# A change to a kernel

A Trainium2 kernel in raw Bass. Each change is traced through the code before it is run; then its result is given, and at the end why.

## The inputs

From the reference program:

~~~python
kernel_name = 'mk_conv_preact_d1_conv_nhwc768_04c878'
_drawn_inputs = setup_inputs
def setup_inputs(seed: int = 0):
    np.random.seed(seed)
    _w = jnp.asarray
    def _rec_inputs():
        import jax
        import jax.numpy as jnp
        _gk = jax.random.key(seed)
        x = -0.0001538 + 1 * jax.random.normal(jax.random.fold_in(_gk, 1), (8, 32, 32, 768), jnp.float32)
        return x
    x = _rec_inputs()
    def _L0_conv_setup():
        import jax, jax.numpy as jnp
        import numpy as np
        NUM_HEADS = 12
        DIM = 768
        HEAD_DIM = DIM // NUM_HEADS
        SCALE = HEAD_DIM ** (-0.5)
        def _rot_half(t):
            d = t.shape[-1] // 2
            return jnp.concatenate([-t[..., d:], t[..., :d]], axis=-1)
        def _apply_rope_cat(t, rope):
            sin, cos = jnp.split(rope, 2, axis=-1)
            return t * cos + _rot_half(t) * sin
        key = jax.random.key(seed)
        ks = jax.random.split(key, 6)
        B, H, W = (8, 32, 32)
        x = jax.random.normal(ks[0], (B, H, W, DIM), dtype=jnp.float32)
        rope = jax.random.normal(ks[1], (H * W, 2 * HEAD_DIM), dtype=jnp.float32)
        qkv_w = jax.random.normal(ks[2], (DIM, 3 * DIM), dtype=jnp.float32) * DIM ** (-0.5)
        qkv_b = jax.random.normal(ks[3], (3 * DIM,), dtype=jnp.float32) * 0.02
        proj_w = jax.random.normal(ks[4], (DIM, DIM), dtype=jnp.float32) * DIM ** (-0.5)
        proj_b = jax.random.normal(ks[5], (DIM,), dtype=jnp.float32) * 0.02
        return {'x': x, 'rope': rope, 'qkv_w': qkv_w, 'qkv_b': qkv_b, 'proj_w': proj_w, 'proj_b': proj_b}
    _L0_conv_all = _L0_conv_setup()
    _L0_conv_in = {k: v for k, v in _L0_conv_all.items() if k in ('rope', 'qkv_w', 'qkv_b', 'proj_w', 'proj_b', )}
    del _L0_conv_all
    return {
        "x": x,
        "L0_conv_rope": _L0_conv_in["rope"],
        "L0_conv_qkv_w": _L0_conv_in["qkv_w"],
        "L0_conv_qkv_b": _L0_conv_in["qkv_b"],
        "L0_conv_proj_w": _L0_conv_in["proj_w"],
        "L0_conv_proj_b": _L0_conv_in["proj_b"],
    }
def setup_inputs(seed=0):
    import zlib
    import numpy as np
    out = dict(_drawn_inputs(seed))
    spreads = {}
    factors = {'L0_conv_proj_b': 2.98}
    for name, (base, spread) in spreads.items():
        noise = np.random.default_rng([zlib.crc32(name.encode()), seed]).standard_normal(out[name].shape)
        drawn = base * np.exp(spread * noise) if base else spread * noise
        out[name] = jnp.asarray(drawn.astype(out[name].dtype))
    for name, factor in factors.items():
        out[name] = (out[name] * factor).astype(out[name].dtype)
    return out
~~~

## The kernel

This version passes the check below. Parts that the changes do not touch are left out, as marked.

~~~python
from contextlib import ExitStack
import concourse.bass as bass
from concourse import mybir
B, N, C, H = 8, 1024, 768, 12
D = C // H
P = 128
CT = C // P
PAIRS = H // 2
GROUP = C // 32
GROUP_P = GROUP // CT
Q = 512
KT = N // P
STEPS = 2 * 2 * (KT // 2)
UNITS = 4
EPS = 1e-5
SCALE = float(D) ** -0.5
WSLOTS = PAIRS + 2
PROD = 3 * CT
MID, LAST, FINAL = "mid", "last", "final"
X_JOBS = [("tr", 1), ("q", 0), ("q", 1), ("k", 0), ("k", 1), ("v", 0), ("v", 1), ("tr", 0)]
X_FIRST = 7
V_PLAN = {8: [("v", 0, 5)], 9: [("v", 0, 5)], 10: [("v", 0, 5)], 11: [("v", 0, 3), ("v", 1, 2)],
          12: [("v", 1, 5)], 13: [("v", 1, 5)], 14: [("v", 1, 6)]}
X_PLAN = {
    MID: {0: [("q", 0, 9)], 1: [("q", 0, 9)], 2: [("q", 1, 9)], 3: [("q", 1, 9)],
          4: [("k", 0, 9)], 5: [("k", 0, 9)], 6: [("k", 1, 9)], 7: [("k", 1, 9)],
          **V_PLAN},
    LAST: {4: [("q", 0, 18)], 5: [("q", 1, 18)], 6: [("k", 0, 18)], 7: [("k", 1, 18)],
           **V_PLAN},
    FINAL: {},
}
EVAC = {
    MID: {1: ("q", 0), 3: ("q", 1), 5: ("k", 0), 7: ("k", 1), 11: ("v", 0), 14: ("v", 1)},
    LAST: {4: ("q", 0), 5: ("q", 1), 6: ("k", 0), 7: ("k", 1), 11: ("v", 0), 14: ("v", 1)},
    FINAL: {},
}
def mx(head, half, lo, hi, nxt=False):
    return [("max", head, half, i, nxt) for i in range(lo, hi)]
Y_PLAN = {
    0: (mx(0, 1, 0, 2), mx(0, 1, 2, 4)), 1: (mx(0, 1, 4, 6), mx(0, 1, 6, 8)),
    2: ([("row", 0, 1, False)], [("sum", -1)]),
    3: (mx(1, 0, 0, 2), mx(1, 0, 2, 3)), 4: (mx(1, 0, 3, 5), mx(1, 0, 5, 6)),
    5: (mx(1, 0, 6, 7), mx(1, 0, 7, 8)), 6: ([("row", 1, 0, False)], [("sum", 0)]),
    7: (mx(1, 1, 0, 1), mx(1, 1, 1, 3)), 8: (mx(1, 1, 3, 4), mx(1, 1, 4, 5)),
    9: (mx(1, 1, 5, 6), mx(1, 1, 6, 8)), 10: ([("row", 1, 1, False)], [("sum", 1)]),
    12: ([("sum", 2)], []),
    13: (mx(0, 0, 0, 2, True), mx(0, 0, 2, 4, True)),
    14: (mx(0, 0, 4, 6, True), mx(0, 0, 6, 8, True)),
    15: ([("row", 0, 0, True)], []),
}
Y_FIRST = 9
def y_plan(kind):
    keep = lambda jobs: [j for j in jobs if kind != FINAL or j[-1] is not True]
    return {s: (keep(a), keep(b)) for s, (a, b) in Y_PLAN.items()}
def y_index(kind):
    order = [j for s in sorted(Y_PLAN) for part in y_plan(kind)[s] for j in part]
    return {j: n for n, j in enumerate(order)}
Y_JOBS = len(y_index(MID))
Y_LAST = len(y_index(FINAL))
ROW_0 = y_index(MID)[("row", 0, 0, True)]
POOL_SETUP, DVE_SETUP = 6, 8
def ahead(eng, *values):
    for value in values:
        if not isinstance(value, int):
            eng.to_reg(value)
    return values
def each_iteration(eng, body):
    with eng.Fori(0, B - 1) as b:
        with eng.Fori(0, PAIRS - 1) as p:
            body(b * PAIRS + p, b, p, MID)
        body(b * PAIRS + (PAIRS - 1), b, PAIRS - 1, LAST)
    with eng.Fori(0, PAIRS - 1) as p:
        body(p + (B - 1) * PAIRS, B - 1, p, MID)
    body(B * PAIRS - 1, B - 1, PAIRS - 1, FINAL)
def phase1(nc, xT, wqkv, bqkv, ropeT, od, rd):
    fp32, f32r = mybir.dt.float32, mybir.dt.float32r
    ALU, ACT, AX = mybir.AluOpType, mybir.ActivationFunctionType, mybir.AxisListType
    x_v = xT.rearrange("b (p t) n -> b t p n", t=CT)
    w_v = wqkv.rearrange("s o (p t) n -> s o p (t n)", t=CT)
    with ExitStack() as ctx:
        def sb(name, shape, dt=fp32):
            return ctx.enter_context(nc.sbuf_tensor(name, shape, dt))
        def ps(name, shape):
            return ctx.enter_context(nc.psum_tensor(name, shape, fp32))
        def sem(name):
            return ctx.enter_context(nc.semaphore(name))
# ... lines 87 to 93 left out
        rot = sb("rot", [P, N])
        hi = {"q": sb("q_hi", [P, N], f32r), "k": sb("k_hi", [P, N], f32r)}
        lo = {"q": sb("q_lo", [P, N], f32r), "k": sb("k_lo", [P, N], f32r)}
        qa = [sb(f"qa{h}", [P, N], f32r) for h in range(2)]
        qb = [sb(f"qb{h}", [P, N], f32r) for h in range(2)]
# ... lines 99 to 157 left out
        gn_dve, gn_pe, gn_pool = sem("gn_dve"), sem("gn_pe"), sem("gn_pool")
        def x_count(it, job):
            return it * len(X_JOBS) + X_FIRST + X_JOBS.index(job) + 1
        def y_count(it, n):
            return it * Y_JOBS + Y_FIRST + n + 1
        def w_job(it, o):
            return it * 3 + {"k": 4, "v": 5, "q": 6}[o]
        def x_taken(it, job):
            return x_count(it, job) + 1
        def y_taken(it, n):
            return y_count(it, n) + 1
        W_BUF = {"q": 0, "k": 1, "v": 0}
        block = ctx.enter_context(nc.Block())
        @block.sync
        def _(sp):
            def load_w(job, slot, o):
                job, slot = ahead(sp, job, slot)
                if not (isinstance(job, int) and job == 0):
                    sp.wait_ge(wlo_done, job)
                sp.dma_start(w_raw[:], w_v[bass.ds(slot, 1), "qkv".index(o)]).then_inc(w_load, 16)
            def load_norm_tile(b, t):
                b, split = ahead(sp, b, b * CT + (t - 1))
                if t >= 2:
                    sp.wait_ge(xlo_done, split)
                sp.dma_start(xs[:, t % 2, :], x_v[bass.ds(b, 1), t]).then_inc(xn_load[t % 2], 16)
# ... lines 183 to 189 left out
            def spread(split, h):
                sp.wait_ge(qklo_done, split)
                part = slice(h * D, h * D + D)
                for dst, src in ((qa[h][0:D, :], hi["q"]), (qa[h][D:P, :], lo["q"]), (qb[h][0:D, :], hi["q"]),
                                 (ka[h][0:D, :], hi["k"]), (ka[h][D:P, :], hi["k"]), (kb[h][0:D, :], lo["k"])):
                    sp.dma_start(dst.bitcast(fp32), src[part, :].bitcast(fp32)).then_inc(set_load[h], 16)
            def sums_to_columns(it, h, taken):
                lo_rows, taken = ahead(sp, it * 4 + (3 if h == 0 else 1), taken)
                sp.wait_ge(lorow_done, lo_rows)
                sp.wait_ge(y_free, taken)
                sp.dma_start(cols[:, 0, :], rows[0:1, :]).then_inc(cols_load, 16)
                sp.dma_start(cols[:, 1, :], rows[D:D + 1, :]).then_inc(cols_load, 16)
# ... lines 202 to 211 left out
            def store_output(it, h):
                slot, outputs = ahead(sp, it + 1 if h == 0 else it, it * 2 + (3 if h == 0 else 2))
                sp.wait_ge(out_done, outputs)
                sp.dma_start(od[bass.ds(slot, 1), h * D:h * D + D, :],
                             recip_b[h * D:h * D + D, :]).then_inc(od_store, 16)
# ... lines 217 to 236 left out
            def body(it, b, p, kind):
                e = it + 1
                nxt = kind != FINAL
                Y = y_index(kind)
                norm = kind == LAST
                old, split = ahead(sp, it * STEPS + 1, it * 2 + 2)
                sp.wait_ge(st_done, old)
                spread(split, 1)
                if nxt:
                    if not (isinstance(b, int) and b == B - 1):
                        used, normed, nb = ahead(sp, it + CT, b * CT + CT, b + 1)
                        sp.wait_ge(xst_done, used)
                        sp.wait_ge(xlo_done, normed)
                        sp.dma_start(xs[:, 0, :], x_v[bass.ds(nb, 1), bass.ds(p, 1)]).then_inc(xst_load, 16)
                    if norm:
                        used, _ = ahead(sp, it + (CT + 1), w_job(it, "k"))
                        sp.wait_ge(xst_done, used)
                    load_w(w_job(it, "k"), (p + 1) % PAIRS if norm else p + 1, "k")
                if norm:
                    for t in range(CT):
                        load_norm_tile(b + 1, t)
                sums_to_columns(it, 1, y_taken(it, Y[("sum", -1)]))
                if nxt:
                    load_w(w_job(it, "v"), (p + 1) % PAIRS if norm else p + 1, "v")
                if kind == MID:
                    rotate(e, "q")
                spread_reciprocals(it, 1)
                store_output(it, 1)
                if kind == LAST:
                    rotate(e, "q")
                if nxt:
                    load_w(w_job(it, "q"), p + 2, "q")
                    rotate(e, "k")
                sums_to_columns(it, 0, y_taken(it, Y[("sum", 1)]))
                if nxt:
                    old, split = ahead(sp, it * STEPS + (STEPS // 2 + 1), e * 2 + 2)
                    sp.wait_ge(st_done, old)
                    spread(split, 0)
                spread_reciprocals(it, 0)
                store_output(it, 0)
# ... lines 277 to 283 left out
        def _(pool):
# ... lines 285 to 299 left out
            g.affine_select(out=gv, in_=gv, compare_op=ALU.is_ge, fill=0.0, base=GROUP_P - 1,
                            pattern=[[GROUP_P, P // GROUP_P], [0, GROUP_P]],
                            channel_multiplier=-1).then_inc(pool_setup, 1)
            def split_w(job, o, free):
                pool.wait_ge(whi_done, job + 1)
                if free is not None:
                    pool.wait_ge(x_done, free)
                g.tensor_tensor(w_lo[:, W_BUF[o], :], w_raw[:], w_hi[:, W_BUF[o], :],
                                ALU.subtract).then_inc(wlo_done, 1)
            def rope(e, o):
                pool.wait_ge(rot_load[o], e * 64 + 64)
                g.tensor_tensor(raw[o][:], raw[o][:], cos2[:], ALU.mult).then_inc(mul1_done, 1)
                g.tensor_tensor(rot[:], rot[:], sin2[:], ALU.mult).then_inc(mul_done, 1)
            def add_up(it, s, Y):
                u, r = divmod(s, 4)
                if r == 0:
                    return
                pool.wait_ge(hi_done, it * STEPS + s + 1)
                if r == 1:
                    pool.wait_ge(fold_done, it * 4 + u + 1)
                    g.tensor_tensor(acc[:], p_hi[:, 0], p_hi[:, 1], ALU.add).then_inc(acc_done, 1)
                else:
                    pool.wait_ge(acc_done, it * 12 + 3 * u + r + 2)
                    g.tensor_tensor(acc[:], acc[:], p_hi[:, r], ALU.add).then_inc(acc_done, 1)
                if r == 3:
                    pool.wait_ge(acc_done, it * 12 + 3 * u + 6)
                    pool.wait_ge(y_done, y_count(it, Y[("sum", u - 1)]))
                    g.tensor_tensor(acc_sum[:], acc[:, 0], acc[:, 1], ALU.add).then_inc(fold_done, 1)
            def normalise(it, h, folds=None):
                if h == 1:
                    pool.wait_ge(fold_done, folds)
                pool.wait_ge(rb_load, it * 32 + (32 if h == 0 else 16))
                pool.wait_ge(u_free, it * 4 + (3 if h == 0 else 1))
                part = slice(h * D, h * D + D)
                g.tensor_tensor(recip_b[part, :], numer[part, :], recip_b[part, :],
                                ALU.mult).then_inc(out_done, 1)
                if h == 1:
                    pool.wait_ge(out_done, it * 2 + 2)
            def group_rstd(b):
                pool.wait_ge(gn_dve, b * 5 + 5)
                g.tensor_tensor(rstd[:], gvar[:], minus_half[:], ALU.pow).then_inc(gn_pool, 1)
            group_rstd(0)
            split_w(0, "q", None)
            split_w(1, "k", None)
            split_w(2, "v", 2)
            rope(0, "q")
            rope(0, "k")
            split_w(3, "q", 6)
            def body(it, b, p, kind):
                Y = y_index(kind)
                nxt = kind != FINAL
                for s in range(STEPS):
                    if s == 0 and kind == LAST:
                        group_rstd(b + 1)
                    if s + 1 < STEPS:
                        add_up(it, s + 1, Y)
                    if nxt and s == 2:
                        split_w(w_job(it, "k"), "k", it * 8 + 4)
                    if nxt and s == (5 if kind == MID else 7):
                        rope(it + 1, "q")
                    if s == 6:
                        normalise(it, 1, it * 4 + 3)
                        if nxt:
                            split_w(w_job(it, "v"), "v", x_count(it, ("q", 1)))
                    if nxt and s == 9:
                        rope(it + 1, "k")
                    if s == 14:
                        normalise(it, 0)
                    if nxt and s == 15:
                        split_w(w_job(it, "q"), "q", x_count(it, ("v", 1)))
            each_iteration(pool, body)
            normalise(B * PAIRS, 1, B * PAIRS * 4 + 1)
        @block.scalar
        def _(act):
            a = nc.scalar
            def split_w(job, o, free):
                act.wait_ge(w_load, job * 16 + 16)
                if free is not None:
                    act.wait_ge(x_done, free)
                a.copy(w_hi[:, W_BUF[o], :], w_raw[:]).then_inc(whi_done, 1)
            def exps(it, s):
                u, r = divmod(s, 4)
                act.wait_ge(st_done, it * STEPS + s + 2)
                act.wait_ge(pv_done, it * STEPS + s + 1)
                act.wait_ge(acc_done, it * 12 + 3 * u + max(r, 1))
                a.activation(p_hi[:, r], st[:, s % 2], ACT.Exp, scale=SCALE).then_inc(hi_done, 1)
                a.activation(st[:, s % 2], st[:, s % 2], ACT.Exp, scale=SCALE).then_inc(exp_done, 1)
            def evacuate(e, count, o, half):
                act.wait_ge(bias_done, e + 1)
                if o != "v" and half == 0 and not (isinstance(e, int) and e == 0):
                    act.wait_ge(qklo_done, e * 2 + ("qk".index(o) - 1))
                act.wait_ge(x_done, count)
                n = "qkv".index(o)
                a.activation(raw[o][:, half * Q:half * Q + Q], bx[:], ACT.Identity,
                             bias=bias_now[:, n:n + 1]).then_inc(x_free, 1)
            def round_qk(e, o):
                n = "qk".index(o)
                act.wait_ge(add_done, e * 2 + n + 1)
                if not (isinstance(e, int) and e == 0):
                    act.wait_ge(set_load[1], e * 96)
                a.copy(hi[o][:], raw[o][:]).then_inc(qkhi_done, 1)
            def v_hi(e, h, count, free):
                act.wait_ge(x_done, count)
                if free is not None:
                    act.wait_ge(pv_done, free)
                a.copy(vs[h][:, :, D:2 * D], bx[:].rearrange("p (t d) -> p t d", d=D)).then_inc(vhi_done, 1)
            def minus_max_row(e, h, half, count):
                act.wait_ge(y_done, count)
                a.copy(qb[h][D:D + 1, half * Q:half * Q + Q], by[D:D + 1, :]).then_inc(y_free, 1)
            def hi_sum_row(it, u, count):
                act.wait_ge(y_done, count)
                if u == 0:
                    act.wait_ge(cols_load, it * 64 + 32)
                elif u == 2:
                    act.wait_ge(cols_load, it * 64 + 64)
                half = u % 2
                a.copy(rows[0:1, half * Q:half * Q + Q], by[0:1, :]).then_inc(y_free, 1)
            def unit_out(it, u):
                act.wait_ge(pv_done, it * STEPS + 4 * u + 8)
                act.wait_ge(u_free, it * 4 + u + 1)
                a.copy(t1[:], u1[D:P, :]).then_inc(t1_done, 1)
                if u == 0:
                    act.wait_ge(cols_load, it * 64 + 32)
                elif u == 2:
                    act.wait_ge(cols_load, it * 64 + 64)
                half = u % 2
                a.copy(rows[D:D + 1, half * Q:half * Q + Q], u2[D:D + 1, :]).then_inc(lorow_done, 1)
            def round_x(b, t):
                act.wait_ge(xnorm_done, b * CT + t + 1)
                a.copy(xn_hi[:, t, :], xs[:, t % 2, :]).then_inc(xhi_done, 1)
            act.wait_ge(consts_dma, 80)
            act.wait_ge(dve_setup, DVE_SETUP)
            act.wait_ge(pool_setup, POOL_SETUP)
            split_w(0, "q", None)
            for t in range(CT):
                round_x(0, t)
            split_w(1, "k", None)
            evacuate(0, 1, "q", 0)
            evacuate(0, 2, "q", 1)
            split_w(2, "v", 2)
            evacuate(0, 3, "k", 0)
            evacuate(0, 4, "k", 1)
            round_qk(0, "q")
            evacuate(0, 5, "v", 0)
            evacuate(0, 6, "v", 1)
            round_qk(0, "k")
            v_hi(0, 0, 7, None)
            split_w(3, "q", 6)
            minus_max_row(0, 0, 0, Y_FIRST)
            exps(0, 0)
            def body(it, b, p, kind):
                Y = y_index(kind)
                nxt = kind != FINAL
                e = it + 1
                for s in range(STEPS):
                    if s == 0:
                        v_hi(it, 1, x_count(it, ("tr", 1)), it * STEPS + 4)
                    if s < STEPS - 1:
                        exps(it, s + 1)
                    if kind == LAST and 1 <= s <= 3:
                        round_x(b + 1, 2 * (s - 1))
                        round_x(b + 1, 2 * (s - 1) + 1)
                    if s == 2:
                        minus_max_row(it, 0, 1, y_count(it, Y[("row", 0, 1, False)]))
                        hi_sum_row(it, -1, y_count(it, Y[("sum", -1)]))
                    if s == 6:
                        minus_max_row(it, 1, 0, y_count(it, Y[("row", 1, 0, False)]))
                        hi_sum_row(it, 0, y_count(it, Y[("sum", 0)]))
                    if s == 10:
                        minus_max_row(it, 1, 1, y_count(it, Y[("row", 1, 1, False)]))
                        hi_sum_row(it, 1, y_count(it, Y[("sum", 1)]))
                    if s == 12:
                        hi_sum_row(it, 2, y_count(it, Y[("sum", 2)]))
                    if nxt and s == 15:
                        minus_max_row(e, 0, 0, y_count(it, Y[("row", 0, 0, True)]))
                    if s % 4 == 3:
                        unit_out(it, s // 4)
                    if s in EVAC[kind]:
                        o, half = EVAC[kind][s]
                        evacuate(e, x_count(it, (o, half)), o, half)
                    if nxt and s == 2:
                        split_w(w_job(it, "k"), "k", it * 8 + 4)
                    if nxt and s == 6:
                        split_w(w_job(it, "v"), "v", x_count(it, ("q", 1)))
                    if nxt and s == (6 if kind == MID else 8):
                        round_qk(e, "q")
                    if nxt and s == 10:
                        round_qk(e, "k")
                    if nxt and s == 15:
                        exps(it, STEPS)
                        v_hi(e, 0, x_count(it, ("tr", 0)), it * STEPS + 12)
                        split_w(w_job(it, "q"), "q", x_count(it, ("v", 1)))
            each_iteration(act, body)
            hi_sum_row(B * PAIRS, -1, y_count(B * PAIRS - 1, Y_LAST))
        @block.vector
        def _(dve):
            v = nc.vector
            def tile_stats(n, k):
                dve.wait_ge(xst_load, n * 16 + 16)
                v.bn_stats(stats[:, bass.ds(k * 2, 1), :], xs[:, 0, 0:Q])
                v.bn_stats(stats[:, bass.ds(k * 2 + 1, 1), :], xs[:, 0, Q:N]).then_inc(xst_done, 1)
            def group_stats(b, n):
                dve.wait_ge(xst_done, n)
                v.memset(gdev[:], 0.0)
                v.bn_aggr(mv[:], stats[:].rearrange("p k s -> p (k s)")).then_inc(gn_dve, 1)
                dve.wait_ge(gn_pe, b * 2 + 1)
                v.tensor_copy(gmean[:], bx[:, 0:1]).then_inc(gn_dve, 1)
                dve.wait_ge(gn_dve, b * 5 + 2)
                v.tensor_tensor(gdev[:, 0:1], mv[:, 0:1], gmean[:], ALU.subtract).then_inc(gn_dve, 1)
                dve.wait_ge(gn_dve, b * 5 + 3)
                v.scalar_tensor_tensor(gdev[:, 1:2], gdev[:, 0:1], gdev[:, 0:1], mv[:, 1:2],
                                       ALU.mult, ALU.add).then_inc(gn_dve, 1)
                dve.wait_ge(gn_pe, b * 2 + 2)
                v.tensor_scalar(gvar[:], bx[:, 2:3], EPS, None, ALU.add).then_inc(gn_dve, 1)
                dve.wait_ge(gn_pool, b + 1)
            def norm_tile(b, t):
                dve.wait_ge(xn_load[t % 2], b * 48 + 16 * (t // 2) + 16)
                v.tensor_scalar(xs[:, t % 2, :], xs[:, t % 2, :], gmean[:], rstd[:],
                                ALU.subtract, ALU.mult).then_inc(xnorm_done, 1)
            def x_lo(b, t):
                dve.wait_ge(xhi_done, b * CT + t + 1)
                v.tensor_tensor(xn_lo[:, t, :], xs[:, t % 2, :], xn_hi[:, t, :],
                                ALU.subtract).then_inc(xlo_done, 1)
            def pair_bias(pair):
                v.tensor_copy(bias_now[:], bias[:, bass.ds(pair, 1), :]).then_inc(bias_done, 1)
            def p_low(it, s):
                dve.wait_ge(exp_done, it * STEPS + s + 1)
                dve.wait_ge(pv_done, it * STEPS + s + 3)
                v.tensor_tensor(p_lo[:, s % 2], st[:, s % 2], p_hi[:, s % 4],
                                ALU.subtract).then_inc(lo_done, 1)
            def rope_add(e, o):
                n = "qk".index(o)
                dve.wait_ge(mul1_done, e * 2 + n + 1)
                dve.wait_ge(mul_done, e * 2 + n + 1)
                v.tensor_tensor(raw[o][:], raw[o][:], rot[:], ALU.add).then_inc(add_done, 1)
            def qk_lo(e, o):
                n = "qk".index(o)
                dve.wait_ge(qkhi_done, e * 2 + n + 1)
                v.tensor_tensor(lo[o][:], raw[o][:], hi[o][:], ALU.subtract).then_inc(qklo_done, 1)
            def v_lo(e, h):
                dve.wait_ge(vhi_done, e * 2 + h + 1)
                v.tensor_tensor(vs[h][:, :, 0:D], bx[:].rearrange("p (t d) -> p t d", d=D),
                                vs[h][:, :, D:2 * D], ALU.subtract).then_inc(x_free, 1)
            def maximum(count, i):
                dve.wait_ge(y_done, count)
                v.tensor_reduce(maxes[:, i // 2, i % 2:i % 2 + 1], by[:], AX.X, ALU.max,
                                negate=True).then_inc(y_free, 1)
                if i == 7:
                    dve.wait_ge(y_free, count + 1)
                    v.tensor_tensor(neg_m[:], maxes[:, :, 0], maxes[:, :, 1], ALU.min).then_inc(negm_done, 1)
            def unit_sum(it, u):
                h, half = divmod(u, 2)
                dve.wait_ge(t1_done, it * 4 + u + 1)
                v.tensor_tensor(t1[:], u1[0:D, :], t1[:], ALU.add).then_inc(t2_done, 1)
                dve.wait_ge(t2_done, it * 4 + u + 1)
                if u == 0:
                    dve.wait_ge(out_done, it * 2 + 1)
                elif u == 2:
                    dve.wait_ge(out_done, it * 2 + 2)
                v.tensor_tensor(numer[h * D:h * D + D, half * Q:half * Q + Q], u2[0:D, :], t1[:],
                                ALU.add).then_inc(u_free, 1)
            def reciprocals(it, h):
                n = it * 2 + (2 if h == 0 else 1)
                dve.wait_ge(cols_load, it * 64 + (64 if h == 0 else 32))
                v.tensor_tensor(cols[:, 0, :], cols[:, 0, :], cols[:, 1, :], ALU.add).then_inc(colsum_done, 1)
                dve.wait_ge(colsum_done, n)
                v.reciprocal(cols_inv[:], cols[:, 0, :]).then_inc(recip_done, 1)
# ... lines 567 to 584 left out
            for t in range(CT):
                tile_stats(t, t)
            group_stats(0, CT)
            for t in range(CT):
                norm_tile(0, t)
                if t >= 1:
                    x_lo(0, t - 1)
            x_lo(0, CT - 1)
            rope_add(0, "q")
            qk_lo(0, "q")
            rope_add(0, "k")
            qk_lo(0, "k")
            v_lo(0, 0)
            for i in range(8):
                maximum(i + 1, i)
            p_low(0, 0)
            def body(it, b, p, kind):
                Y, plan = y_index(kind), y_plan(kind)
                nxt = kind != FINAL
                e = it + 1
                def maxima(jobs):
                    for j in jobs:
                        if j[0] == "max":
                            maximum(y_count(it, Y[j]), j[3])
                for s in range(STEPS):
                    before, after = plan.get(s, ([], []))
                    if s == 0:
                        v_lo(it, 1)
                        if nxt:
                            pair_bias(p + 1 if kind == MID else 0)
                        if kind == LAST:
                            tile_stats(it + CT, CT - 1)
                    maxima(before)
                    if s < STEPS - 1 or nxt:
                        p_low(it, s + 1)
                    maxima(after)
                    if kind == LAST and s == 0:
                        group_stats(b + 1, it + (CT + 1))
                    if kind == LAST and 1 <= s <= 3:
                        for t in (2 * s - 2, 2 * s - 1):
                            norm_tile(b + 1, t)
                        for t in (2 * s - 2, 2 * s - 1):
                            x_lo(b + 1, t)
                    if s == 4:
                        reciprocals(it, 1)
                    if nxt and s == (6 if kind == MID else 8):
                        rope_add(e, "q")
                        qk_lo(e, "q")
                    if kind == MID and s == 8 and not (isinstance(b, int) and b == B - 1):
                        tile_stats(it + CT, p)
                    if nxt and s == 10:
                        rope_add(e, "k")
                        qk_lo(e, "k")
                    if s == 12:
                        reciprocals(it, 0)
                    if s % 4 == 3:
                        unit_sum(it, s // 4)
                    if nxt and s == 15:
                        v_lo(e, 0)
            each_iteration(dve, body)
            reciprocals(B * PAIRS, 1)
        @block.tensor
        def _(pe):
            t_ = nc.tensor
            def project(e, o, half, first, last, xc, w):
                for i in range(first, last):
                    t, kind = divmod(i, 3)
                    if i == 0:
                        pe.wait_ge(x_free, xc)
                        pe.wait_ge(wlo_done, w + 1)
                    wt, xt = ((w_hi, xn_hi), (w_hi, xn_lo), (w_lo, xn_hi))[kind]
                    m = t_.matmul(bx[:], wt[:, W_BUF[o], t * P:t * P + P], xt[:, t, half * Q:half * Q + Q],
                                  start=i == 0, stop=i == PROD - 1)
                    if i == PROD - 1:
                        m.then_inc(x_done, 1)
            def transpose_v(h, xc):
                pe.wait_ge(x_free, xc)
                part = slice(h * D, h * D + D)
                t_.matmul(bx[:, 0:D], raw["v"][part, 0:P], ident[part, part], start=True, stop=True)
                for t in range(1, KT):
                    m = t_.transpose(bx[:, t * D:t * D + D], raw["v"][part, t * P:t * P + P], ident[part, part])
                m.then_inc(x_done, 1)
            def group_mean(b, xc):
                if xc is not None:
                    pe.wait_ge(x_free, xc)
                pe.wait_ge(gn_dve, b * 5 + 1)
                t_.matmul(bx[:, 0:1], group[:], mv[:, 0:1], start=True, stop=True).then_inc(gn_pe, 1)
                pe.wait_ge(gn_dve, b * 5 + 4)
                t_.matmul(bx[:, 2:3], group[:], gdev[:, 1:2], start=True, stop=True).then_inc(gn_pe, 1)
            def scores(it, s):
                h, half, kp = s // 8 % 2, s // 4 % 2, s % 4
                if s % 4 == 0:
                    pe.wait_ge(set_load[h], (it + s // STEPS) * 96 + 96)
                    if s % STEPS == 0:
                        pe.wait_ge(y_free, y_taken(it + s // STEPS - 1, ROW_0))
                    else:
                        pe.wait_ge(y_free, y_taken(it, y_index(MID)[("row", h, half, False)]))
                pe.wait_ge(lo_done, it * STEPS + s + 1)
                for j in range(2):
                    key = slice((2 * kp + j) * P, (2 * kp + j) * P + P)
                    qs = slice(half * Q, half * Q + Q)
                    t_.matmul(st[:, s % 2, j, :], ka[h][:, key], qa[h][:, qs], start=True, stop=False)
                    m = t_.matmul(st[:, s % 2, j, :], kb[h][0:D + 1, key], qb[h][0:D + 1, qs],
                                  start=False, stop=True)
                m.then_inc(st_done, 1)
            def values(it, s):
                u, kp = divmod(s, 4)
                h = u // 2
                if kp == 0:
                    if u == 0:
                        pe.wait_ge(x_free, x_taken(it - 1, ("tr", 0)))
                    elif u == 2:
                        pe.wait_ge(x_free, x_taken(it, ("tr", 1)))
                    pe.wait_ge(u_free, it * 4 + u + 1)
                    pe.wait_ge(lorow_done, it * 4 + u + 1)
                pe.wait_ge(hi_done, it * STEPS + s + 1)
                for j in range(2):
                    t_.matmul(u1[:], vs[h][:, 2 * kp + j, 0:2 * D], p_hi[:, s % 4, j, :],
                              start=kp == 0 and j == 0, stop=kp == 3 and j == 1)
                pe.wait_ge(lo_done, it * STEPS + s + 3)
                for j in range(2):
                    m = t_.matmul(u2[:], vs[h][:, 2 * kp + j, D:3 * D], p_lo[:, s % 2, j, :],
                                  start=kp == 0 and j == 0, stop=kp == 3 and j == 1)
                m.then_inc(pv_done, 1)
            def y_job(it, e, j, count):
                pe.wait_ge(y_free, count)
                if j[0] == "max":
                    _, h, half, i, _ = j
                    if i == 0 and half == 0:
                        pe.wait_ge(set_load[h], e * 96 + 96)
                    qt, kh = half * 4 + i // 2, i % 2
                    m = t_.matmul(by[:], qa[h][:, qt * P:qt * P + P], ka[h][:, kh * Q:kh * Q + Q],
                                  start=True, stop=True)
                elif j[0] == "row":
                    _, h, half, _ = j
                    pe.wait_ge(negm_done, e * 4 + 2 * h + half + 1)
                    for i in range(4):
                        m = t_.matmul(by[:, i * P:i * P + P], neg_m[:, i:i + 1].to_broadcast([P, P]),
                                      ident_r[:], start=True, stop=True)
                else:
                    pe.wait_ge(fold_done, it * 4 + j[1] + 2)
                    m = t_.matmul(by[:], ones[:], acc_sum[:], start=True, stop=True)
                m.then_inc(y_done, 1)
            pe.wait_ge(dve_setup, DVE_SETUP)
            pe.wait_ge(pool_setup, POOL_SETUP)
            group_mean(0, None)
            pe.wait_ge(xlo_done, CT)
            for n, (o, half) in enumerate([("q", 0), ("q", 1), ("k", 0), ("k", 1), ("v", 0), ("v", 1)]):
                project(0, o, half, 0, PROD, n + 1, n // 2)
            transpose_v(0, X_FIRST)
            for i in range(8):
                y_job(0, 0, ("max", 0, 0, i, False), i + 1)
            y_job(0, 0, ("row", 0, 0, False), Y_FIRST)
            scores(0, 0)
            def body(it, b, p, kind):
                Y, plan = y_index(kind), y_plan(kind)
                e = it + 1
                done = {}
                def projections(s, part, parts):
                    todo = [(o, half) for o, half, n in X_PLAN[kind].get(s, []) for _ in range(n)]
                    for o, half in todo[len(todo) * part // parts:len(todo) * (part + 1) // parts]:
                        i = done.get((o, half), 0)
                        if kind == LAST and (o, half, i) == ("q", 0, 0):
                            pe.wait_ge(xlo_done, b * CT + 2 * CT)
                        w = it * 3 + {"q": 3, "k": 4, "v": 5}[o]
                        project(e, o, half, i, i + 1, x_count(it, (o, half)), w)
                        done[(o, half)] = i + 1
                def y_jobs(jobs):
                    for j in jobs:
                        y_job(it, e if j[-1] is True else it, j, y_count(it, Y[j]))
                for s in range(STEPS):
                    before, after = plan.get(s, ([], []))
                    if s == 0:
                        transpose_v(1, x_count(it, ("tr", 1)))
                    if s < STEPS - 1:
                        scores(it, s + 1)
                    y_jobs(before[:1])
                    projections(s, 0, 2)
                    y_jobs(before[1:])
                    values(it, s)
                    y_jobs(after[:1])
                    projections(s, 1, 2)
                    y_jobs(after[1:])
                    if kind == LAST and s == 0:
                        group_mean(b + 1, x_count(it, ("q", 0)))
                    if kind != FINAL and s == STEPS - 1:
                        scores(it, STEPS)
                        transpose_v(0, x_count(it, ("tr", 0)))
            each_iteration(pe, body)
            last = B * PAIRS - 1
            y_job(last, last, ("sum", 3), y_count(last, Y_LAST))
def phase2(nc, xT, wp, bp, od, out):
    fp32, f32r = mybir.dt.float32, mybir.dt.float32r
    ALU = mybir.AluOpType
    wp_v = wp.rearrange("(t p) n -> p t n", p=P)
    x_v = xT.rearrange("b (t p) n -> b p t n", p=P)
    out_v = out.rearrange("b (t p) n -> b p t n", p=P)
    od_v = od.rearrange("s p n -> p s n")
    with ExitStack() as ctx:
        def sb(name, shape, dt=fp32):
            return ctx.enter_context(nc.sbuf_tensor(name, shape, dt))
        def sem(name):
            return ctx.enter_context(nc.semaphore(name))
# ... lines 788 to 794 left out
        banks = [ctx.enter_context(nc.psum_tensor(f"proj{c}", [P, Q], fp32)) for c in range(CT)]
# ... lines 796 to 803 left out
        def _(sp):
            sp.dma_start(w_raw[:], wp_v).then_inc(w_load, 16)
            sp.dma_start(bias[:], bp).then_inc(w_load, 16)
            def load(b, h, first):
                cols = slice(h * Q, h * Q + Q)
                b, slot, split, stored = ahead(sp, b, b * PAIRS + 1, b * 2 + (h - 1), b * 16)
                if not first:
                    sp.wait_ge(lo_done, split)
                sp.dma_start(att[h][:], od_v[:, bass.ds(slot, PAIRS), cols]).then_inc(att_load[h], 16)
                if not first:
                    sp.wait_ge(out_store[h], stored)
                sp.dma_start(res[h][:], x_v[bass.ds(b, 1), :, :, cols]).then_inc(res_load[h], 16)
            def store(b, h):
                b, done = ahead(sp, b, b * 12 + (6 * h + 6))
                sp.wait_ge(out_done, done)
                sp.dma_start(out_v[bass.ds(b, 1), :, :, h * Q:h * Q + Q], res[h][:]).then_inc(out_store[h], 16)
            load(0, 0, True)
            load(0, 1, True)
            with sp.Fori(0, B - 1) as b:
# ... lines 823 to 833 left out
            def split(b, h, first):
                act.wait_ge(att_load[h], b * 16 + 16)
                if not first:
                    act.wait_ge(proj_done, b * 12 + (6 * h - 6))
                nc.scalar.copy(att_hi[h][:], att[h][:]).then_inc(hi_done, 1)
# ... lines 839 to 847 left out
            def split(b, h, first):
                dve.wait_ge(hi_done, b * 2 + h + 1)
                if not first:
                    dve.wait_ge(proj_done, b * 12 + (6 * h - 6))
                nc.vector.tensor_tensor(att_lo[h][:], att[h][:], att_hi[h][:], ALU.subtract).then_inc(lo_done, 1)
            def finish(b, h):
                dve.wait_ge(res_load[h], b * 16 + 16)
                for c in range(CT):
                    dve.wait_ge(proj_done, b * 12 + (6 * h + c + 1))
                    nc.vector.scalar_tensor_tensor(res[h][:, c, :], banks[c][:], bias[:, c:c + 1], res[h][:, c, :],
                                                   ALU.add, ALU.add).then_inc(out_done, 1)
# ... lines 859 to 885 left out
def build(nc, xT, wqkv, bqkv, ropeT, wp, bp, out):
    fp32 = mybir.dt.float32
    od = nc.dram_tensor("attention_out", [B * PAIRS + 1, P, N], fp32, kind="Internal").ap()
    rd = nc.dram_tensor("reciprocals", [N], fp32, kind="Internal").ap()
    phase1(nc, xT, wqkv, bqkv, ropeT, od, rd)
    phase2(nc, xT, wp, bp, od, out)
def kernel(x, L0_conv_rope, L0_conv_qkv_w, L0_conv_qkv_b, L0_conv_proj_w, L0_conv_proj_b):
# ... lines 893 to 906 left out
    args = [nc.dram_tensor(n, v.shape, mybir.dt.from_np(v.dtype), kind="ExternalInput").ap()
            for n, v in arrays.items()]
    out = nc.dram_tensor("yT", [B, C, N], mybir.dt.float32, kind="ExternalOutput").ap()
# ... lines 910 to 914 left out
~~~

## The check

Each version is built for the chip and then run in the instruction-level simulator with its race detector on. The run must end, and the outputs must be finite and agree with the reference within bounds. A version can fail by a data race, a semaphore race, a deadlock, NaN or inf, wrong values, a read of memory that it has not written, or a refusal by the build. The simulator fills memory that was never written with NaN and refuses most reads of bytes that still belong to an earlier tile.

## Change 1, to the kernel above

~~~diff
--- before.py
+++ after.py
@@ -19,41 +19,49 @@
 MID, LAST, FINAL = "mid", "last", "final"
 X_JOBS = [("tr", 1), ("q", 0), ("q", 1), ("k", 0), ("k", 1), ("v", 0), ("v", 1), ("tr", 0)]
 X_FIRST = 7
-V_PLAN = {8: [("v", 0, 5)], 9: [("v", 0, 5)], 10: [("v", 0, 5)], 11: [("v", 0, 3), ("v", 1, 2)],
-          12: [("v", 1, 5)], 13: [("v", 1, 5)], 14: [("v", 1, 6)]}
+V_PLAN = {8: ([("v", 0, 2)], [("v", 0, 3)]), 9: ([("v", 0, 4)], [("v", 0, 4)]), 10: ([("v", 0, 5)], []),
+          11: ([("v", 1, 5)], [("v", 1, 5)]), 12: ([("v", 1, 2)], [("v", 1, 2)]),
+          13: ([("v", 1, 2)], [("v", 1, 2)])}
 X_PLAN = {
-    MID: {0: [("q", 0, 9)], 1: [("q", 0, 9)], 2: [("q", 1, 9)], 3: [("q", 1, 9)],
-          4: [("k", 0, 9)], 5: [("k", 0, 9)], 6: [("k", 1, 9)], 7: [("k", 1, 9)],
+    MID: {0: ([], [("q", 0, 8)]), 1: ([("q", 0, 5)], [("q", 0, 5)]),
+          2: ([("q", 1, 5)], [("q", 1, 5)]), 3: ([("q", 1, 4)], [("q", 1, 4)]),
+          4: ([("k", 0, 5)], [("k", 0, 5)]), 5: ([("k", 0, 4)], [("k", 0, 4)]),
+          6: ([("k", 1, 6)], [("k", 1, 6)]), 7: ([("k", 1, 6)], []),
           **V_PLAN},
-    LAST: {4: [("q", 0, 18)], 5: [("q", 1, 18)], 6: [("k", 0, 18)], 7: [("k", 1, 18)],
+    LAST: {4: ([("q", 0, 9)], [("q", 0, 9)]), 5: ([("q", 1, 9)], [("q", 1, 9)]),
+           6: ([("k", 0, 9)], [("k", 0, 9)]), 7: ([("k", 1, 9)], [("k", 1, 9)]),
            **V_PLAN},
     FINAL: {},
 }
 EVAC = {
-    MID: {1: ("q", 0), 3: ("q", 1), 5: ("k", 0), 7: ("k", 1), 11: ("v", 0), 14: ("v", 1)},
-    LAST: {4: ("q", 0), 5: ("q", 1), 6: ("k", 0), 7: ("k", 1), 11: ("v", 0), 14: ("v", 1)},
+    MID: {1: ("q", 0), 3: ("q", 1), 5: ("k", 0), 7: ("k", 1), 10: ("v", 0), 13: ("v", 1)},
+    LAST: {4: ("q", 0), 5: ("q", 1), 6: ("k", 0), 7: ("k", 1), 10: ("v", 0), 13: ("v", 1)},
     FINAL: {},
 }
-def mx(head, half, lo, hi, nxt=False):
-    return [("max", head, half, i, nxt) for i in range(lo, hi)]
+def mx(head, half, i, nxt=False):
+    return [("max", head, half, i, nxt)]
 Y_PLAN = {
-    0: (mx(0, 1, 0, 2), mx(0, 1, 2, 4)), 1: (mx(0, 1, 4, 6), mx(0, 1, 6, 8)),
-    2: ([("row", 0, 1, False)], [("sum", -1)]),
-    3: (mx(1, 0, 0, 2), mx(1, 0, 2, 3)), 4: (mx(1, 0, 3, 5), mx(1, 0, 5, 6)),
-    5: (mx(1, 0, 6, 7), mx(1, 0, 7, 8)), 6: ([("row", 1, 0, False)], [("sum", 0)]),
-    7: (mx(1, 1, 0, 1), mx(1, 1, 1, 3)), 8: (mx(1, 1, 3, 4), mx(1, 1, 4, 5)),
-    9: (mx(1, 1, 5, 6), mx(1, 1, 6, 8)), 10: ([("row", 1, 1, False)], [("sum", 1)]),
-    12: ([("sum", 2)], []),
-    13: (mx(0, 0, 0, 2, True), mx(0, 0, 2, 4, True)),
-    14: (mx(0, 0, 4, 6, True), mx(0, 0, 6, 8, True)),
-    15: ([("row", 0, 0, True)], []),
+    0: (mx(0, 1, 3), mx(0, 1, 4), mx(0, 1, 5), []),
+    1: (mx(0, 1, 6), mx(0, 1, 7), [("row", 0, 1, False)], []),
+    2: ([], [("sum", -1)], mx(1, 0, 0), []),
+    3: (mx(1, 0, 1), mx(1, 0, 2), mx(1, 0, 3), []),
+    4: (mx(1, 0, 4), mx(1, 0, 5), mx(1, 0, 6), []),
+    5: (mx(1, 0, 7), [("row", 1, 0, False)], [], [("sum", 0)]),
+    6: (mx(1, 1, 0), mx(1, 1, 1), mx(1, 1, 2), []),
+    7: (mx(1, 1, 3), mx(1, 1, 4), mx(1, 1, 5), []),
+    8: (mx(1, 1, 6), mx(1, 1, 7), [("row", 1, 1, False)], []),
+    9: ([], [], [("sum", 1)], []),
+    12: (mx(0, 0, 0, True), mx(0, 0, 1, True), mx(0, 0, 2, True), [("sum", 2)]),
+    13: (mx(0, 0, 3, True), mx(0, 0, 4, True), mx(0, 0, 5, True), mx(0, 0, 6, True)),
+    14: (mx(0, 0, 7, True), [("row", 0, 0, True)], [], []),
+    15: (mx(0, 1, 0, True), mx(0, 1, 1, True), mx(0, 1, 2, True), []),
 }
-Y_FIRST = 9
+Y_FIRST = 12
 def y_plan(kind):
     keep = lambda jobs: [j for j in jobs if kind != FINAL or j[-1] is not True]
-    return {s: (keep(a), keep(b)) for s, (a, b) in Y_PLAN.items()}
+    return [tuple(keep(jobs) for jobs in Y_PLAN.get(s, ([], [], [], []))) for s in range(STEPS)]
 def y_index(kind):
-    order = [j for s in sorted(Y_PLAN) for part in y_plan(kind)[s] for j in part]
+    order = [j for places in y_plan(kind) for jobs in places for j in jobs]
     return {j: n for n, j in enumerate(order)}
 Y_JOBS = len(y_index(MID))
 Y_LAST = len(y_index(FINAL))
@@ -359,13 +367,13 @@
                         rope(it + 1, "q")
                     if s == 6:
                         normalise(it, 1, it * 4 + 3)
-                        if nxt:
-                            split_w(w_job(it, "v"), "v", x_count(it, ("q", 1)))
-                    if nxt and s == 9:
+                    if nxt and s == (4 if kind == MID else 6):
+                        split_w(w_job(it, "v"), "v", x_count(it, ("q", 1)))
+                    if nxt and s == 8:
                         rope(it + 1, "k")
                     if s == 14:
                         normalise(it, 0)
-                    if nxt and s == 15:
+                    if nxt and s == 14:
                         split_w(w_job(it, "q"), "q", x_count(it, ("v", 1)))
             each_iteration(pool, body)
             normalise(B * PAIRS, 1, B * PAIRS * 4 + 1)
@@ -445,33 +453,25 @@
             round_qk(0, "k")
             v_hi(0, 0, 7, None)
             split_w(3, "q", 6)
-            minus_max_row(0, 0, 0, Y_FIRST)
+            minus_max_row(0, 0, 0, Y_FIRST - 3)
             exps(0, 0)
             def body(it, b, p, kind):
-                Y = y_index(kind)
+                Y, plan = y_index(kind), y_plan(kind)
                 nxt = kind != FINAL
                 e = it + 1
                 for s in range(STEPS):
                     if s == 0:
                         v_hi(it, 1, x_count(it, ("tr", 1)), it * STEPS + 4)
-                    if s < STEPS - 1:
+                    if s < STEPS - 1 or nxt:
                         exps(it, s + 1)
                     if kind == LAST and 1 <= s <= 3:
                         round_x(b + 1, 2 * (s - 1))
                         round_x(b + 1, 2 * (s - 1) + 1)
-                    if s == 2:
-                        minus_max_row(it, 0, 1, y_count(it, Y[("row", 0, 1, False)]))
-                        hi_sum_row(it, -1, y_count(it, Y[("sum", -1)]))
-                    if s == 6:
-                        minus_max_row(it, 1, 0, y_count(it, Y[("row", 1, 0, False)]))
-                        hi_sum_row(it, 0, y_count(it, Y[("sum", 0)]))
-                    if s == 10:
-                        minus_max_row(it, 1, 1, y_count(it, Y[("row", 1, 1, False)]))
-                        hi_sum_row(it, 1, y_count(it, Y[("sum", 1)]))
-                    if s == 12:
-                        hi_sum_row(it, 2, y_count(it, Y[("sum", 2)]))
-                    if nxt and s == 15:
-                        minus_max_row(e, 0, 0, y_count(it, Y[("row", 0, 0, True)]))
+                    for j in [j for place in plan[s] for j in place]:
+                        if j[0] == "row":
+                            minus_max_row(e if j[-1] else it, j[1], j[2], y_count(it, Y[j]))
+                        elif j[0] == "sum":
+                            hi_sum_row(it, j[1], y_count(it, Y[j]))
                     if s % 4 == 3:
                         unit_out(it, s // 4)
                     if s in EVAC[kind]:
@@ -479,14 +479,13 @@
                         evacuate(e, x_count(it, (o, half)), o, half)
                     if nxt and s == 2:
                         split_w(w_job(it, "k"), "k", it * 8 + 4)
-                    if nxt and s == 6:
+                    if nxt and s == (4 if kind == MID else 6):
                         split_w(w_job(it, "v"), "v", x_count(it, ("q", 1)))
-                    if nxt and s == (6 if kind == MID else 8):
+                    if nxt and s == (7 if kind == MID else 8):
                         round_qk(e, "q")
                     if nxt and s == 10:
                         round_qk(e, "k")
-                    if nxt and s == 15:
-                        exps(it, STEPS)
+                    if nxt and s == 14:
                         v_hi(e, 0, x_count(it, ("tr", 0)), it * STEPS + 12)
                         split_w(w_job(it, "q"), "q", x_count(it, ("v", 1)))
             each_iteration(act, body)
@@ -598,6 +597,8 @@
             for i in range(8):
                 maximum(i + 1, i)
             p_low(0, 0)
+            for i in range(3):
+                maximum(Y_FIRST - 2 + i, i)
             def body(it, b, p, kind):
                 Y, plan = y_index(kind), y_plan(kind)
                 nxt = kind != FINAL
@@ -607,17 +608,16 @@
                         if j[0] == "max":
                             maximum(y_count(it, Y[j]), j[3])
                 for s in range(STEPS):
-                    before, after = plan.get(s, ([], []))
                     if s == 0:
                         v_lo(it, 1)
                         if nxt:
                             pair_bias(p + 1 if kind == MID else 0)
                         if kind == LAST:
                             tile_stats(it + CT, CT - 1)
-                    maxima(before)
+                    maxima(plan[s][0] + plan[s][1])
                     if s < STEPS - 1 or nxt:
                         p_low(it, s + 1)
-                    maxima(after)
+                    maxima(plan[s][2] + plan[s][3])
                     if kind == LAST and s == 0:
                         group_stats(b + 1, it + (CT + 1))
                     if kind == LAST and 1 <= s <= 3:
@@ -627,19 +627,19 @@
                             x_lo(b + 1, t)
                     if s == 4:
                         reciprocals(it, 1)
-                    if nxt and s == (6 if kind == MID else 8):
+                    if nxt and s == (7 if kind == MID else 8):
                         rope_add(e, "q")
                         qk_lo(e, "q")
-                    if kind == MID and s == 8 and not (isinstance(b, int) and b == B - 1):
-                        tile_stats(it + CT, p)
                     if nxt and s == 10:
                         rope_add(e, "k")
                         qk_lo(e, "k")
+                    if kind == MID and s == 11 and not (isinstance(b, int) and b == B - 1):
+                        tile_stats(it + CT, p)
                     if s == 12:
                         reciprocals(it, 0)
                     if s % 4 == 3:
                         unit_sum(it, s // 4)
-                    if nxt and s == 15:
+                    if nxt and s == 14:
                         v_lo(e, 0)
             each_iteration(dve, body)
             reciprocals(B * PAIRS, 1)
@@ -734,42 +734,41 @@
             transpose_v(0, X_FIRST)
             for i in range(8):
                 y_job(0, 0, ("max", 0, 0, i, False), i + 1)
-            y_job(0, 0, ("row", 0, 0, False), Y_FIRST)
+            y_job(0, 0, ("row", 0, 0, False), Y_FIRST - 3)
             scores(0, 0)
+            for i in range(3):
+                y_job(0, 0, ("max", 0, 1, i, False), Y_FIRST - 2 + i)
             def body(it, b, p, kind):
                 Y, plan = y_index(kind), y_plan(kind)
                 e = it + 1
                 done = {}
-                def projections(s, part, parts):
-                    todo = [(o, half) for o, half, n in X_PLAN[kind].get(s, []) for _ in range(n)]
-                    for o, half in todo[len(todo) * part // parts:len(todo) * (part + 1) // parts]:
+                def projections(s, part):
+                    for o, half, n in X_PLAN[kind].get(s, ([], []))[part]:
                         i = done.get((o, half), 0)
                         if kind == LAST and (o, half, i) == ("q", 0, 0):
                             pe.wait_ge(xlo_done, b * CT + 2 * CT)
                         w = it * 3 + {"q": 3, "k": 4, "v": 5}[o]
-                        project(e, o, half, i, i + 1, x_count(it, (o, half)), w)
-                        done[(o, half)] = i + 1
+                        project(e, o, half, i, i + n, x_count(it, (o, half)), w)
+                        done[(o, half)] = i + n
                 def y_jobs(jobs):
                     for j in jobs:
                         y_job(it, e if j[-1] is True else it, j, y_count(it, Y[j]))
                 for s in range(STEPS):
-                    before, after = plan.get(s, ([], []))
                     if s == 0:
                         transpose_v(1, x_count(it, ("tr", 1)))
-                    if s < STEPS - 1:
+                    if s < STEPS - 1 or kind != FINAL:
                         scores(it, s + 1)
-                    y_jobs(before[:1])
-                    projections(s, 0, 2)
-                    y_jobs(before[1:])
+                    y_jobs(plan[s][0])
+                    projections(s, 0)
+                    if kind != FINAL and s == 14:
+                        transpose_v(0, x_count(it, ("tr", 0)))
+                    y_jobs(plan[s][1])
                     values(it, s)
-                    y_jobs(after[:1])
-                    projections(s, 1, 2)
-                    y_jobs(after[1:])
+                    y_jobs(plan[s][2])
+                    projections(s, 1)
+                    y_jobs(plan[s][3])
                     if kind == LAST and s == 0:
                         group_mean(b + 1, x_count(it, ("q", 0)))
-                    if kind != FINAL and s == STEPS - 1:
-                        scores(it, STEPS)
-                        transpose_v(0, x_count(it, ("tr", 0)))
             each_iteration(pe, body)
             last = B * PAIRS - 1
             y_job(last, last, ("sum", 3), y_count(last, Y_LAST))
~~~

### Trace

1. The diff, in order.
- `V_PLAN`, `X_PLAN`: projections split explicitly into two parts per step (bx, `x_done`, `x_free`). `EVAC`: v halves move from steps 11/14 to 10/13.
- `mx`, `Y_PLAN`, `Y_FIRST`, `y_plan`, `y_index`: by-jobs in four places per step; three maxima of (0,1) move to the previous iteration (by, maxes, neg_m, `y_done`, `y_free`, `negm_done`).
- Pool: v split at 4/6, k rope at 8, q split at 14.
- Scalar: row and sum jobs follow the plan; `exps(16)` leads step 15; v split 4/6, `round_qk` q at 7, `v_hi(e,0)` and q split at 14.
- Vector: three prologue maxima; q add at 7, `tile_stats` at 11, `v_lo(e,0)` at 14.
- Tensor: three prologue jobs; `scores(16)` leads step 15; `transpose_v(0)` at 14.

2. Projection totals. MID q0 8+10=18, q1 10+8, k0 10+8, k1 12+6; v0 5+8+5, v1 10+4+4. LAST is 9+9 for each q and k half. All equal `PROD`=18, so `stop` and `x_done` fire once each. Every `EVAC` step is the step where its half ends. The order q0,q1,k0,k1,v0,v1,tr0 matches `X_JOBS`.

3. Do the by-counts still fit? Jobs in a MID iteration: 5 maxima and a row, sum −1, 8+row, sum 0, 8+row, sum 1, 3 maxima, sum 2, 5 maxima, row, 3 maxima = 40, as before. The prologue runs 8+1+3=12=`Y_FIRST`. Its row waits `Y_FIRST - 3`=9, which with y_free starting at 1 means 8 frees; the maxima wait 10, 11, 12. Scalar's row waits y_done 9, and Vector's maxima wait 10..12. These agree.

4. Does `scores(0,0)` wait for its row? `y_taken(-1, ROW_0)` = −40+12+ROW_0+2. ROW_0 has three maxima after it, so it is 36, giving 10: init 1 plus nine frees. Correct. In later iterations it is the same row freed by Scalar at step 14.

5. FINAL drops every True job. `j[-1] is not True` keeps `("sum", 1)`, since 1 is not the object True. Rows with False lie before step 12, so `y_index(MID)` in `scores` gives the same indices. `sum 2` and `Y_LAST` use the FINAL index. The maxima (0,1,0..2) for FINAL come from the preceding MID; for a batch's first pair from LAST, with e = it+1. No gap.

6. Can maxes or neg_m be overwritten early? The i=7 fold reads maxes; the next i=0 maximum waits y_done of a job queued behind the row, and the row waits `negm_done`. neg_m is next written after a later y_done, and matmuls complete in program order per the Trainium skill's TensorE page. Ordered.

7. Operand copies. `max(0,0,0,True)` at 12 waits `set_load[0]` at e*96+96; the (0,1,·,True) jobs follow it. The writes of `spread(split, 0)` wait st_done it*16+9, which is scores 7; the False maxima of head 0 end at step 1, ahead of it. For head 1, `max(1,0,0)` now at step 2 still waits `set_load[1]`; spread 1 waits st_done it*16+1, scores 15 of the previous pair, past all its maxima. No stale read.

8. Does step 12 deadlock on set_load[0]? SP first needs lorow it*4+3 (Scalar step 7), sum 1 taken (step 9), qklo of k (step 10). The last needs Pool's rope k at 8, which needs `rotate(e,"k")`, after the q weight load, after Pool's v split (4 or 6) and `normalise(it, 1)` at 6. None requires Tensor beyond step 11. rotate is left out; its visible place on SP is unchanged. No cycle in the printed lines.

9. The v split at 4 (MID). Scalar waits x_done of q1 (ends step 3) and w_load; SP loads v after the k split (Pool step 2) and sum −1 taken (Scalar step 2). w_hi buffer 0 is released by that x_done; PE's v starts at 8. LAST: q1 ends at 5, split at 6. In LAST Pool's q rope at 7 comes after `normalise` at 6, matching SP's order; in MID rope at 5 precedes it, again matching.

10. LAST steps 0 to 2. Scalar handles row (0,1) after `round_x` at step 1, which waits on Vector's norm. `group_stats` at Vector step 0 needs `group_mean` at the end of PE step 0, reached once max 5 is issued after `p_low(1)` frees 4. PE's sum −1 at step 2 then waits for Scalar's row; norm tiles 0 and 1 do not depend on it. Closes.

11. Step 14. PE: scores 15, max 7, `transpose_v(0)`, row, values 14. The transpose waits x_free, from the v1 evacuation at Scalar step 13. The row waits Vector's first work of step 14. Scalar takes `exps(15)`, the row, `v_hi`, q split; `v_hi` waits pv_done it*16+12, which with 4 initial is values 7, the last read of vs[0]. `v_lo` follows vhi_done. The q split waits x_done of v1; Pool's matching split follows `normalise(it, 0)`, whose reciprocals come from Vector step 12. No loop.

12. Step 15. `scores(16)` writes st slot 0 and waits lo_done it*16+17, with 2 initial: p_low 14, done at Vector step 13. That p_low followed both exponentials. `exps(16)` writes p_hi slot 0: pv_done it*16+17 is values 12, and acc_done it*12+13 with 3 initial is the add of p_hi 0 and 1 in unit 3. `p_low(16)` waits pv_done it*16+19, values 14, releasing p_lo slot 0. Max 2 of (0,1) follows p_low 16 on Vector, whose inputs do not need it. `unit_out(3)` needs values 15, which needs p_low 15. Clean.

13. Sums. acc_sum is rewritten at Pool steps 2, 6, 10, 14 after y_done of sums −1, 0, 1, 2, which PE issues at 2, 5, 9, 12, each after its fold. In step 12, sum 2 is in the last place, after max 2, which needs p_low 13 and so `exps(13)`; Scalar issues that before the sum. Row buffers keep the cols_load waits for u 0 and 2.

14. `tile_stats` at 11 waits a load issued early in the body; its xst_done is needed only in the next body. `pair_bias` stays behind `v_lo(it,1)`, after the last evacuation. `round_qk` q and `rope_add` q move together to 7, after Pool's rope at 5; `unit_out(1)` precedes `round_qk` on Scalar.

15. Weighing. Riskiest is `scores(16)` and `exps(16)` moved ahead of values 15; `lo_done, it * STEPS + s + 1` and `acc_done, it * 12 + 3 * u + max(r, 1)` close them. No new operand shape or memory appears. Left-out lines (rotate, spread_reciprocals, setup counts) are a small residue. The forecast is a pass.

Verdict before the run: it passes the check (chance of passing: 87 in 100).

### Result

The version deadlocked.

~~~text
DeadlockException: Deadlock detected!
simulate(): machine quiescent with 7 timeline(s) still parked — deadlock:
  Core 0: DVE waits for PE, PE waits for ACT, ACT waits for DVE.
  The program has branches, so an instruction said to be still to come may never run.
  Core 0: DVE is stuck at I-3046 (TensorReduce, kernel.py:544): y_done (Sem110) is 219 and must be >= 220. PE I-3982 (Matmult, kernel.py:716) adds 1 on each pass of its loop, and PE is stuck in that loop at I-6983; 148 more instructions would add to it.
  Core 0: PE is stuck at I-6983 (FusedRegOps, just before kernel.py:716): y_free (Sem111) is 219 and must be >= 220. ACT I-1407 (TensorCopy, kernel.py:416) adds 1 on each pass of its loop, and ACT is stuck in that loop at I-1749; 148 more instructions would add to it.
  Core 0: ACT is stuck at I-1749 (TensorCopy, kernel.py:437): xnorm_done (Sem144) is 8 and must be >= 9. DVE I-3025 (TensorScalarPtr, kernel.py:516) adds 1 on each pass of its loop, and DVE is stuck in that loop at I-3046; 5 more instructions would add to it.
  Core 0: PL is stuck at I-6896 (FusedRegOps, just before kernel.py:315): whi_done (Sem116) is 19 and must be >= 20. ACT I-1447 (TensorCopy, kernel.py:387) adds 1 on each pass of its loop, and ACT is stuck in that loop at I-1749; 8 more instructions would add to it.
  Core 0: SP is stuck at I-6858 (FusedRegOps, just before kernel.py:190): xlo_done (Sem146) is 8 and must be >= 9. DVE I-3033 (TensorTensor, kernel.py:520) adds 1 on each pass of its loop, and DVE is stuck in that loop at I-3046; 5 more instructions would add to it.
~~~

## Trying a fix

The run stops at step 2 of the first `LAST` pair, `it` = 5. `y_count(5, 7)` is 220, so DVE waits for `max(1,0,0)`, which `Y_PLAN` now puts in place 2 of step 2. PE cannot issue that job: its `y_free` 220 needs `hi_sum_row` for `("sum", -1)` on ACT. ACT stands before it in `round_x(1, 2)`, since `xnorm_done` 9 is 1*6+2+1. DVE's `norm_tile(1, 2)` comes after the blocked maximum. The new step 2 maximum closes the cycle; trace step 10 looked at tiles 0 and 1 only. SP (tile 4, `xlo_done` 9) and Pool (`whi_done`) wait behind it.

A repair must free the by-bank without a norm tile of that step. Taking ACT's row and sum jobs ahead of `round_x` does so at steps 1 to 3 and keeps the new plan.

~~~diff
--- before.py
+++ after.py
@@ -465,7 +465,4 @@
                     if s < STEPS - 1 or nxt:
                         exps(it, s + 1)
-                    if kind == LAST and 1 <= s <= 3:
-                        round_x(b + 1, 2 * (s - 1))
-                        round_x(b + 1, 2 * (s - 1) + 1)
                     for j in [j for place in plan[s] for j in place]:
                         if j[0] == "row":
@@ -473,4 +470,7 @@
                         elif j[0] == "sum":
                             hi_sum_row(it, j[1], y_count(it, Y[j]))
+                    if kind == LAST and 1 <= s <= 3:
+                        round_x(b + 1, 2 * (s - 1))
+                        round_x(b + 1, 2 * (s - 1) + 1)
                     if s % 4 == 3:
                         unit_out(it, s // 4)
~~~

At step 1 the row needs only maxima that DVE takes before its norm tiles; at step 2 sum −1 needs the previous fold and that row. ACT then frees the bank, DVE passes the maximum and normalises tiles 2 and 3. No count changes, and `unit_out(0)` still follows tiles 4 and 5. The risk is a later fault in `LAST` or `FINAL`, which had not run; their printed waits appear to close, with `rotate` left out. Chance of passing: 88 in 100.

The patched version passed the check.

The run confirms that the order closes; the patched version was not run on a chip. It cures the cycle and keeps the plan. It gives up `round_x` ahead of the row at step 1; at step 3 `Y_PLAN` has no row or sum. "A repair must free the by-bank without a norm tile of that step" is too strict: by the printed waits, Vector could also take its step 2 `norm_tile` and `x_lo` calls ahead of that maximum, and Scalar's order could stay (not run). "which had not run" is true of `FINAL`; `LAST` had reached step 2.

## Why change 1 failed

Each engine here takes its work in program order, so a wait holds back everything written after it; the Trainium skill states strict FIFO for ScalarE and VectorE. The old plan had no maximum in step 2; the next came in step 3, so the same Scalar order was harmless. A chip would hang too, since none of these waits could be met (not run).

The trace in hindsight. Step 10 went wrong: "norm tiles 0 and 1 do not depend on it. Closes." It named steps 0 to 2 but never asked about the tiles that `round_x` demands in step 2. Listing that step on each queue, Scalar, Tensor and Vector, would have shown the cycle.

Step 10 also says max 5 is issued "after `p_low(1)` frees 4". Max 4 is freed by Vector's `maximum`, in `maxima(plan[s][0] + plan[s][1])`, ahead of `p_low(1)`. Step 15 named `scores(16)` and `exps(16)` as the riskiest place; the message shows no fault there, and the patched version passes with both left as they were.

To carry over. When a job moves to another step of a schedule shared by in-order engines, write out each engine's order for that step in every loop variant, `LAST` included, and follow each wait until it reaches work already issued or returns to its start.
